# A change to a kernel

A Trainium2 kernel in raw Bass. Each change is traced through the code before it is run; then its result is given, and at the end why.

## The inputs

From the reference program:

~~~python
kernel_name = 'mk_gnn_ffn_d1_gnn_r8_c2fb29'
~~~

The reference program's inputs, by name, type and shape:

~~~text
x: float32 [6250, 256]
src: int32 [100000]
dst: int32 [100000]
node_vec: float32 [6250]
L0_gnn_W_deg: float32 [64]
L0_gnn_b_deg: float32 [64]
L0_gnn_W_bet: float32 [64]
L0_gnn_b_bet: float32 [64]
L0_gnn_W_clo: float32 [64]
L0_gnn_b_clo: float32 [64]
L0_gnn_W_eig: float32 [64]
L0_gnn_b_eig: float32 [64]
L0_gnn_W1: float32 [256, 256]
L0_gnn_b1: float32 [256]
L0_gnn_W2: float32 [256, 256]
L0_gnn_b2: float32 [256]
L0_ffn_gamma: float32 [256]
L0_ffn_beta: float32 [256]
L0_ffn_Wr: float32 [256, 8]
L0_ffn_br: float32 [8]
L0_ffn_W1: float32 [8, 256, 512]
L0_ffn_b1: float32 [8, 512]
L0_ffn_W2: float32 [8, 512, 256]
L0_ffn_b2: float32 [8, 256]
~~~

## The kernel

This version passes the check below. Parts that the changes do not touch are left out, as marked.

~~~python
from contextlib import ExitStack
import concourse.bass as bass
from concourse import mybir
ALU = mybir.AluOpType
ACT = mybir.ActivationFunctionType
AX_X = mybir.AxisListType.X
F32 = mybir.dt.float32
F32R = mybir.dt.float32r
BF16 = mybir.dt.bfloat16
I32 = mybir.dt.int32
U32 = mybir.dt.uint32
P = 128
LN_EPS = 1e-5
LO = 64
OH_TILES = 16
GROUP = 7
RINGS = 5
TILE = 256
U_SLOT = 10
ROUTE_SLOT = 15
PLACE_SLOT = 18
GNN_LOADS = 15
SIGNALS = """
    dst_in small_in gnn_in zeroed numbers consts prep_done spare_sent bias_moved rows_zeroed
    beta_bc_ready w1_in b1_in b2_in mix_ps mix_copied mix_ready wrg_ready
    w2_high w2_low onehot onehot_used degree sqrt_in sqrt_out feats_ready feat_kept
    pool_step dve_step
    hid_ps hid_ready gnn_ps x1_ready stats_ready var_ready std_ready norm_ready
    u_ready ut_ps ut_ready logit_ps logits_read mask_ready pos_ps dest_ready fill_ready table_ready
    pads_sent wcur_high wcur_low0 wcur_low1
    xt_ps xn_ready xth_ready xt_ready lead_step lead_ready tanh_ready weight_ready h_ps h_ready hth_first hth_second htl_ready
    y_ps yb_ready y_ready y_sent carried
""".split()
def later(s, d):
    return not isinstance(s, int) or s >= d
def gnn_ffn_kernel(nc, x, dst, node_vec, g_wdeg, g_bdeg, g_wbet, g_bbet, g_wclo, g_bclo, g_weig, g_beig,
                   g_w1, g_b1, g_w2, g_b2, gamma, beta, wr, br, w1, b1, w2, b2, out):
    N, D = x.shape
    E, _, H = w1.shape
    n_edges = dst.shape[0]
    KD, KH = D // P, H // P
    EW = KD * H
    TILES = -(-N // P)
    TAIL = N - (TILES - 1) * P
    GROUPS = TILES // GROUP
    assert GROUPS * GROUP == TILES and RINGS < GROUPS <= RINGS + 2 and D == 256 and H == 512 and E == 8
    assert KH * D == EW
    NPAD = TILES * P
    HI = NPAD // LO
    EP = 125
    ECOLS = n_edges // EP
    CHUNKS = ECOLS // OH_TILES
    assert EP * ECOLS == n_edges and CHUNKS * OH_TILES == ECOLS and CHUNKS == 6 * E + 2
    REGION = NPAD + TILE
    ROW = D + 3
    SLOT_TILES = (2 * N + E * (TILE - 1)) // TILE
    SPARE_AT = E * REGION
    assert SLOT_TILES % 4 == 0
    with ExitStack() as ctx:
        def sb(name, shape, dt):
            return ctx.enter_context(nc.sbuf_tensor(name, shape, dt))
        def sem(name):
            return ctx.enter_context(nc.semaphore(name))
        ctx.enter_context(nc.allow_low_precision(reason="sums of row numbers are exact integers in float32"))
        ctx.enter_context(nc.allow_non_contiguous_dma(reason="a few short vectors are laid over partitions"))
        feat_dram = nc.dram_tensor("feat_dram", (5, NPAD), F32).ap()
        routed = nc.dram_tensor("routed", (SPARE_AT + TILE, ROW), F32).ap()
# ... lines 68 to 80 left out
        fill = sb("fill", [P, E], F32)
        regions = sb("regions", [P, E], F32)
        slot_no = sb("slot_no", [P, SLOT_TILES], F32)
        slot_e = sb("slot_e", [P, SLOT_TILES], F32)
        slot_ei = sb("slot_ei", [P, SLOT_TILES], I32)
        slot_row = sb("slot_row", [P, SLOT_TILES], I32)
        pad_rows = sb("pad_rows", [P, 2, ROW], F32)
        zeros = pad_rows[:, 0, 0:D]
        fence = sb("fence", [P, 1], F32)
        xg = sb("xg", [P, 2, 2, ROW], F32)
# ... lines 91 to 113 left out
        both = sb("both", [P, 2 * GROUP + 1, E], BF16)
        posE = sb("posE", [P, GROUP, E], F32)
        m1 = sb("m1", [P, GROUP], F32)
        m2 = sb("m2", [P, GROUP], F32)
        r1 = sb("r1", [P, GROUP], F32)
        r2 = sb("r2", [P, GROUP], F32)
        valid = sb("valid", [P, 1], F32)
        dest = sb("dest", [P, RINGS, 2, GROUP], U32)
        pad_at = sb("pad_at", [P, E], I32)
        cnt_i = sb("cnt_i", [P, E], I32)
        ntile_i = sb("ntile_i", [P, E], I32)
        ntile = sb("ntile", [P, E], F32)
        cum = sb("cum", [P, 2, 4 + E], F32)
        jump = sb("jump", [P, E], F32)
        ARENA = 13184
        arena = sb("arena", [P, ARENA], F32)
        def view(at, words):
            assert at + words <= ARENA
            return arena[:, at:at + words]
        RW = GROUP * ROW
        ring = [view(r * RW, RW).rearrange("p (j r) -> p j r", r=ROW) for r in range(RINGS)]
# ... lines 135 to 156 left out
        def hist(words):
            used[0] += words
            assert used[0] <= at_feat + 12 * LO
            return view(used[0] - words, words)
# ... lines 161 to 168 left out
        lo_i = view(at_dst + ECOLS, ECOLS).bitcast(I32)
        hi_i = view(at_dst - ECOLS, ECOLS).bitcast(I32)
        at_b2 = 3 * RW
        at_cmp = at_gt
        assert at_b2 + E * D <= RINGS * RW
        ybuf = view(0, 4 * D).rearrange("p (b h d) -> p b h d", b=2, h=2)
        xn = view(4 * D, 2 * KD * TILE).rearrange("p (b k n) -> p b k n", b=2, k=KD)
        b2_bc = view(at_b2, E * D)
        cmp_a = view(at_cmp, SLOT_TILES * E).rearrange("p (s e) -> p s e", e=E)
        cmp_b = view(at_cmp + SLOT_TILES * E, SLOT_TILES * E).rearrange("p (s e) -> p s e", e=E)
        slot_f = view(at_cmp + 2 * SLOT_TILES * E, SLOT_TILES)
        bank = [ctx.enter_context(nc.psum_tensor(f"bank{i}", [P, 512], F32)) for i in range(8)]
        S = {}
# ... lines 182 to 186 left out
        sent = [sem(f"s_sent{r}") for r in range(RINGS)]
        stage_w2 = [sem(f"s_stage_w2_{b}") for b in range(2)]
        xg_in = [sem(f"s_xg_in{r}") for r in range(2)]
        block = ctx.enter_context(nc.Block())
        w2_dram = w2.rearrange("e (k p) d -> e p k d", p=P)
        def node_parts(dram, first, count):
            whole = count if first + count < TILES else count - 1
            parts = [(P, slice(0, whole), dram[first * P:(first + whole) * P, :].rearrange("(j p) d -> p j d", p=P))]
            if whole < count:
                parts.append((TAIL, whole, dram[(first + whole) * P:N, :]))
            return parts
        FIRST_PART = 4
        def store_of(t):
            g, j = divmod(t, GROUP)
            return (0, 16 * g + 16) if j < FIRST_PART else (1, 16 * g + (16 if g + 1 < GROUPS else 32))
        def u_tiles(slot):
            found = []
            for g in range(GROUPS):
                n = slot - GROUP * g - U_SLOT
                if 0 <= n < (GROUP + 1) // 2:
                    found += [GROUP * g + j for j in (2 * n, 2 * n + 1) if j < GROUP]
            return found
        LAST_SLOT = GROUP * (GROUPS - 1) + PLACE_SLOT
        @block.sync
        def _(sp):
# ... lines 212 to 237 left out
            def load_x(g):
                for rows, j, part in node_parts(x, GROUP * g, GROUP):
                    sp.dma_start(ring[g % RINGS][0:rows, j, 0:D], part).then_inc(x_in[g % RINGS], 16)
            def load_features(g):
                sp.dma_start(feat[0:5, g % 2, :], feat_dram[:, g * GROUP * P:(g + 1) * GROUP * P]).then_inc(feat_in[g % 2], 16)
            load_x(0)
            with sp.Fori(1, E // 2) as i:
                for b in range(2):
                    sp.wait_ge(S["w2_low"], 2 * i + b - 1)
                    sp.dma_start(stage[b].rearrange("p (k d) -> p k d", k=KH),
                                 w2_dram[bass.ds(2 * i + b, 1)].rearrange("a p k d -> p (a k) d")).then_inc(stage_w2[b], 16)
            sp.wait_ge(S["feats_ready"], 1)
            sp.dma_start(feat_dram.rearrange("f (h l) -> h f l", l=LO), fw[:, 0:5, :]).then_inc(S["feat_kept"], 16)
            load_x(1)
            sp.wait_ge(S["feat_kept"], 16)
            sp.wait_ge(S["prep_done"], 1)
            load_features(0)
            load_features(1)
            for g in range(2, RINGS):
                load_x(g)
            for g in range(GROUPS):
                for q, (first, count) in enumerate(((0, FIRST_PART), (FIRST_PART, GROUP - FIRST_PART))):
                    sp.wait_ge(S["x1_ready"], GROUP * g + first + count)
                    for rows, j, part in node_parts(out[0:N, :], GROUP * g + first, count):
                        src = ring[g % RINGS][0:rows, first + j, 0:D] if isinstance(j, int) else \
# ... lines 263 to 267 left out
                if g >= 3 and g + 2 < GROUPS:
                    sp.wait_ge(sent[g - 3], 32 * GROUP)
                    load_x(g + 2)
            sp.wait_ge(sent[3], 32 * GROUP)
            sp.wait_ge(sent[4], 32 * GROUP)
            sp.dma_start(b2_bc, b2.rearrange("e d -> (e d)").rearrange("(a n) -> a n", a=1).to_broadcast([P, E * D])).then_inc(S["b2_in"], 16)
            sp.wait_ge(S["fill_ready"], 1)
            for e in range(E):
                row = sp.value_load(pad_at[0:1, e:e + 1], min_val=0, max_val=SPARE_AT - TILE)
                sp.dma_start(routed[bass.ds(row, TILE), :].rearrange("(p h) r -> p h r", h=2), pad_rows[:]).then_inc(S["pads_sent"], 16)
            def load_slot(s, b):
                row = sp.value_load(slot_row[0:1, bass.ds(s, 1)], min_val=0, max_val=SPARE_AT)
                sp.dma_start(xg[:, b, :, :], routed[bass.ds(row, TILE), :].rearrange("(p h) r -> p h r", h=2)).then_inc(xg_in[b], 16)
            sp.wait_ge(S["table_ready"], 1)
            for r in range(RINGS):
                sp.wait_ge(sent[r], 32 * GROUP * len(range(r, GROUPS, RINGS)))
            sp.wait_ge(S["pads_sent"], 16 * E)
            sp.wait_ge(S["spare_sent"], 16)
            load_slot(0, 0)
            load_slot(1, 1)
            with sp.Fori(1, SLOT_TILES // 2) as i:
                for b in range(2):
                    sp.wait_ge(S["weight_ready"], 2 * i + b - 1)
                    sp.wait_ge(S["xt_ps"], 2 * i + b - 1)
                    load_slot(2 * i + b, b)
            sp.wait_ge(S["y_sent"], 32 * SLOT_TILES)
            for t in (TILES - GROUP, TILES - 1):
                q, count = store_of(t)
                sp.wait_ge(x1_kept[q], count)
            sp.wait_ge(S["rows_zeroed"], 16)
        @block.gpsimd
        def _(pool):
            steps = [0]
            def then(ins):
                steps[0] += 1
                ins.then_inc(S["pool_step"], 1)
                pool.wait_ge(S["pool_step"], steps[0])
# ... lines 305 to 313 left out
            then(pool.memset(pad_rows[:, :, D + 1], -1.0))
            pool.memset(fence[:], 0.0).then_inc(S["zeroed"], 1)
            pool.wait_ge(S["small_in"], 32)
            for k in range(KD):
                pool.tensor_copy(beta_bc[:, k, :], gb[:, 1, k:k + 1].to_broadcast([P, P])).then_inc(S["beta_bc_ready"], 1)
            with pool.Fori(0, E // 2) as i:
                for b in range(2):
# ... lines 321 to 348 left out
            pool.wait_ge(S["bias_moved"], 64)
            pool.memset(fence[:], 0.0).then_inc(S["consts"], 1)
            pool.wait_ge(S["mix_copied"], 2)
            pool.tensor_tensor(mix[0:5, :], mix[0:5, :], mix_bias, ALU.add).then_inc(S["mix_ready"], 1)
            then(pool.tensor_tensor(br_bc[:], br_bc[:], br_raw[:], ALU.add))
            pool.wait_ge(S["consts"], 1)
            pool.memset(fence[:], 0.0).then_inc(S["prep_done"], 1)
            for g in range(GROUPS):
                pool.wait_ge(S["dest_ready"], g + 1)
                for j in range(GROUP):
                    rows = TAIL if GROUP * g + j == TILES - 1 else P
                    for k in range(2):
                        pool.indirect_dma_start(
                            out=routed[:, :], out_offset=bass.IndirectOffsetOnAxis(dest[0:rows, g % RINGS, k, j:j + 1], 0),
                            in_=ring[g % RINGS][0:rows, j, :], in_offset=None).then_inc(sent[g % RINGS], 16)
            pool.wait_ge(S["prep_done"], 1)
            pool.memset(fence[:], 0.0).then_inc(S["carried"], 1)
            def carry_waits(n):
                pool.wait_ge(S["carried"], n)
                pool.tensor_tensor(fence[:], fence[:], fence[:], ALU.add).then_inc(S["carried"], 1)
            def send_y(s, q, n):
                pool.wait_ge(S["y_ready"], 2 * s + 2)
                if later(s, 1):
                    pool.wait_ge(S["y_sent"], 32 * s)
                carry_waits(n)
                for h in range(2):
                    pool.indirect_dma_start(out=out[:, :], out_offset=bass.IndirectOffsetOnAxis(y_row[:, q, h:h + 1], 0),
                                            in_=ybuf[:, q % 2, h, :], in_offset=None,
                                            compute_op=ALU.add).then_inc(S["y_sent"], 16)
            def low_weights(s, b, n):
                pool.wait_ge(S["wcur_high"], s + 1)
                carry_waits(n)
                e = pool.value_load(slot_ei[0:1, bass.ds(s, 1)], min_val=0, max_val=E - 1)
                pool.tensor_tensor(w1cur[:, b, 1, H:EW], w1r[:, bass.ds(e * EW + H, H)], w1cur[:, b, 0, H:EW].bitcast(F32),
                                   ALU.subtract).then_inc(S["wcur_low1"], 1)
            pool.wait_ge(S["w1_in"], 16 * KD)
            pool.wait_ge(S["table_ready"], 1)
            for t in (TILES - GROUP, TILES - 1):
                q, count = store_of(t)
                pool.wait_ge(x1_kept[q], count)
            pool.wait_ge(S["rows_zeroed"], 16)
            for s in range(4):
                low_weights(s, s % 2, s + 1)
            for q in range(4):
                send_y(q, q, 2 * q + 5)
                low_weights(q + 4, q % 2, 2 * q + 6)
            with pool.Fori(1, SLOT_TILES // 4 - 1) as i:
                for q in range(4):
                    send_y(4 * i + q, q, 8 * i + 2 * q + 5)
# ... lines 398 to 401 left out
        def _(act):
            with act.Fori(0, E // 2) as i:
                for b in range(2):
                    act.wait_ge(stage_w2[b], 16 * i + 16)
                    act.copy(w2h[:, bass.ds((2 * i + b) * EW, EW)], stage[b]).then_inc(S["w2_high"], 1)
            act.wait_ge(S["small_in"], 32)
            act.wait_ge(S["gnn_in"], 16 * GNN_LOADS)
# ... lines 409 to 415 left out
            for slot in range(LAST_SLOT):
                for t in u_tiles(slot - 1):
                    act.wait_ge(S["ut_ps"], t + 1)
                    if t >= 2:
                        act.wait_ge(S["logit_ps"], t - 1)
                    act.copy(u_t[:, t % 2, :, :],
                             bank[2 + t % 2][:, 0:KD * P].rearrange("p (k n) -> p k n", k=KD)).then_inc(S["ut_ready"], 1)
# ... lines 423 to 440 left out
            def affine(s, b):
                act.wait_ge(S["xt_ps"], s + 1)
                if later(s, 2):
                    act.wait_ge(S["xt_ready"], s - 1)
                for k in range(KD):
                    act.activation(xn[:, b, k, :], bank[b][:, k * TILE:(k + 1) * TILE], ACT.Identity,
                                   bias=gb[:, 1, k:k + 1], scale=gb[:, 0, k:k + 1]).then_inc(S["xn_ready"], 1)
            def tanh(s, b):
                act.wait_ge(S["lead_ready"], s + 1)
                if later(s, 2):
                    act.wait_ge(S["weight_ready"], s - 1)
                act.activation(half_tanh[:, b, :], lead[:, b, 1, :], ACT.Tanh, scale=0.5).then_inc(S["tanh_ready"], 1)
            def high_weights(s, b, e):
                if later(s, 2):
                    act.wait_ge(S["h_ps"], KH * (s - 1))
                act.copy(w1cur[:, b, 0, :], w1r[:, bass.ds(e * EW, EW)]).then_inc(S["wcur_high"], 1)
            def gelu(s, b, m):
                act.wait_ge(S["h_ps"], KH * s + m // 2 * 2 + 2)
                if later(s, 2):
                    act.wait_ge(S["htl_ready"], 2 * (s - 1))
                act.activation(hbuf[:, b, m, :], bank[2 + 2 * b + m // 2][:, (m % 2) * TILE:(m % 2 + 1) * TILE], ACT.Gelu,
                               bias=b1cur[:, b, m:m + 1]).then_inc(S["h_ready"], 1)
            def high_h(s, b):
                act.wait_ge(S["h_ready"], KH * s + 2)
                if later(s, 2):
                    act.wait_ge(S["y_ps"], 2 * (s - 1))
                act.copy(hth[:, b, 0:2, :], hbuf[:, b, 0:2, :]).then_inc(S["hth_first"], 1)
            def scale_y(s, q):
                act.wait_ge(S["yb_ready"], s + 1)
                for h in range(2):
                    act.activation(ybuf[:, q % 2, h, :], ybuf[:, q % 2, h, :], ACT.Copy,
                                   scale=weight[:, q, h:h + 1]).then_inc(S["y_ready"], 1)
            def expert_step(s, q, to_come=4):
                b = q % 2
                gelu(s, b, 0)
                gelu(s, b, 1)
                high_h(s, b)
                gelu(s, b, 2)
                if to_come > 1:
                    affine(s + 1, 1 - b)
                gelu(s, b, 3)
                if to_come > 1:
                    tanh(s + 1, 1 - b)
                if later(s, 2):
                    scale_y(s - 2, (q - 2) % 4)
                if to_come > 2:
                    e = act.value_load(slot_ei[0:1, bass.ds(s + 2, 1)], min_val=0, max_val=E - 1)
                    high_weights(s + 2, b, e)
            act.wait_ge(S["table_ready"], 1)
            act.wait_ge(S["w1_in"], 16 * KD)
            for s in range(2):
                e = act.value_load(slot_ei[0:1, s:s + 1], min_val=0, max_val=E - 1)
                high_weights(s, s, e)
            tanh(0, 0)
            affine(0, 0)
# ... lines 496 to 505 left out
        def _(dve):
            steps = [0]
            def then(ins):
                steps[0] += 1
                ins.then_inc(S["dve_step"], 1)
                dve.wait_ge(S["dve_step"], steps[0])
            dve.wait_ge(S["dst_in"], 16)
            dve.tensor_scalar(hi_i[0:EP, :], dst_i[0:EP, :], 6, None, ALU.logical_shift_right).then_inc(S["dve_step"], 1)
            dve.tensor_scalar(lo_i[0:EP, :], dst_i[0:EP, :], LO - 1, None, ALU.bitwise_and).then_inc(S["dve_step"], 1)
            steps[0] += 2
            dve.wait_ge(S["dve_step"], 2)
# ... lines 517 to 521 left out
            def onehots(c, b):
                cols = bass.ds(c * OH_TILES, OH_TILES)
                dve.tensor_tensor(oh_hi[0:EP, b, :, :], dst_hi[0:EP, cols].unsqueeze(1).to_broadcast([EP, HI, OH_TILES]),
                                  num_hi[0:EP, :, :], ALU.is_equal)
                dve.tensor_tensor(oh_lo[0:EP, b, :, :], dst_lo[0:EP, cols].unsqueeze(1).to_broadcast([EP, LO, OH_TILES]),
                                  num_lo[0:EP, :, :], ALU.is_equal).then_inc(S["onehot"], 1)
# ... lines 528 to 551 left out
            def norm(g):
                if g:
                    dve.wait_ge(S["norm_ready"], g)
                dve.wait_ge(S["stats_ready"], GROUP * (g + 1))
                for j in range(GROUP):
                    last = dve.bn_aggr(mv[:, j, :], stats[:, g % 2, j, :])
                then(last)
                dve.tensor_scalar(rt[:, 0, :], mv[:, :, 1], 1.0 + LN_EPS, LN_EPS * LN_EPS, ALU.mult, ALU.add).then_inc(S["var_ready"], 1)
            def refine(g):
                dve.wait_ge(S["std_ready"], g + 1)
                then(dve.reciprocal(rt[:, 2, :], rt[:, 1, :]))
                then(dve.tensor_tensor(rt[:, 3, :], rt[:, 2, :], rt[:, 2, :], ALU.mult))
                then(dve.tensor_tensor(rt[:, 3, :], rt[:, 3, :], rt[:, 0, :], ALU.mult))
                then(dve.tensor_scalar(rt[:, 3, :], rt[:, 3, :], -0.5, 1.5, ALU.mult, ALU.add))
                then(dve.tensor_tensor(rstd[:, g % RINGS, :], rt[:, 3, :], rt[:, 2, :], ALU.mult))
                dve.scalar_tensor_tensor(nmean[:, g % RINGS, :], mv[:, :, 0], -1.0, rstd[:, g % RINGS, :],
                                         ALU.mult, ALU.mult).then_inc(S["norm_ready"], 1)
            wide = [P, GROUP, E]
            rev_b = rev[:, :].unsqueeze(1).to_broadcast(wide)
            def best_of(of, best, rank, onehot):
                then(dve.tensor_reduce(best[:], of[:], AX_X, ALU.max))
                then(dve.tensor_tensor(eqm[:], of[:], best[:, :].unsqueeze(2).to_broadcast(wide), ALU.is_equal))
                then(dve.tensor_tensor(eqm[:], eqm[:], rev_b, ALU.mult))
                then(dve.tensor_reduce(rank[:], eqm[:], AX_X, ALU.max))
                then(dve.tensor_tensor(onehot[:], rev_b, rank[:, :].unsqueeze(2).to_broadcast(wide), ALU.is_equal))
            def route_first(g):
                dve.wait_ge(S["logit_ps"], GROUP * (g + 1))
                dve.tensor_tensor(lg[:], bank[0][:, 0:GROUP * E].rearrange("p (j e) -> p j e", e=E),
                                  br_bc[:, :].unsqueeze(1).to_broadcast(wide), ALU.add).then_inc(S["logits_read"], 1)
                dve.wait_ge(S["logits_read"], g + 1)
                best_of(lg, m1, r1, oh1)
            def route_second(g):
                then(dve.scalar_tensor_tensor(lg2[:], oh1[:], -3e38, lg[:], ALU.mult, ALU.add))
                best_of(lg2, m2, r2, oh2)
            def route_mask(g):
                if g == GROUPS - 1:
                    dve.tensor_scalar(oh1[:, GROUP - 1, :], oh1[:, GROUP - 1, :], valid[:], None, ALU.mult)
                    then(dve.tensor_scalar(oh2[:, GROUP - 1, :], oh2[:, GROUP - 1, :], valid[:], None, ALU.mult))
                dve.tensor_tensor(both[:, GROUP:2 * GROUP, :], oh1[:], oh2[:], ALU.add).then_inc(S["mask_ready"], 1)
                r = g % RINGS
                dve.tensor_copy(ring[r][:, :, D], node_id[:, g * GROUP:(g + 1) * GROUP])
                dve.tensor_scalar(ring[r][:, :, D + 1], r1[:], -1.0, float(E), ALU.mult, ALU.add)
                dve.tensor_tensor(ring[r][:, :, D + 2], m1[:], m2[:], ALU.subtract)
            def route_places(g):
                r = g % RINGS
                dve.wait_ge(S["pos_ps"], g + 1)
                then(dve.tensor_tensor(posE[:], bank[1][:, 0:GROUP * E].rearrange("p (j e) -> p j e", e=E),
                                       fill[:, :].unsqueeze(1).to_broadcast(wide), ALU.add))
                dve.tensor_tensor(oh1[:], oh1[:], posE[:], ALU.mult)
                then(dve.tensor_tensor(oh2[:], oh2[:], posE[:], ALU.mult))
                dve.tensor_tensor(fill[:], fill[:], bank[1][:, GROUP * E:(GROUP + 1) * E], ALU.add)
                dve.tensor_reduce(dest[:, r, 0, :], oh1[:], AX_X, ALU.add)
                dve.tensor_reduce(dest[:, r, 1, :], oh2[:], AX_X, ALU.add).then_inc(S["dest_ready"], 1)
            dve.wait_ge(S["prep_done"], 1)
            dve.tensor_scalar(valid[:], node_id[:, 0:1], float(TAIL), None, ALU.is_lt)
            ROUTING = ((ROUTE_SLOT, route_first), (ROUTE_SLOT + 1, route_second), (ROUTE_SLOT + 2, route_mask),
                       (PLACE_SLOT, route_places))
            for slot in range(1, LAST_SLOT + 1):
                if slot <= TILES:
                    t = slot - 1
                    g, j = divmod(t, GROUP)
                    if j == 0:
                        dve.wait_ge(x_in[g % RINGS], 16 if g < RINGS else 32 if g + 1 < GROUPS else 48)
                    dve.wait_ge(S["gnn_ps"], t + 1)
                    xr = ring[g % RINGS][:, j, 0:D]
                    dve.tensor_tensor(xr, xr, bank[6 + t % 2][:, 0:D], ALU.add).then_inc(S["x1_ready"], 1)
                    dve.wait_ge(S["x1_ready"], t + 1)
                    dve.bn_stats(stats[:, g % 2, j, :], xr).then_inc(S["stats_ready"], 1)
# ... lines 620 to 622 left out
                    if slot == GROUP * g + GROUP + 1:
                        refine(g)
                for g in range(GROUPS):
                    for at, part in ROUTING:
                        if slot == GROUP * g + at:
                            part(g)
            dve.wait_ge(S["dest_ready"], GROUPS)
            dve.tensor_copy(pad_at[:], fill[:]).then_inc(S["fill_ready"], 1)
            then(dve.tensor_tensor(jump[:], fill[:], regions[:], ALU.subtract))
            then(dve.tensor_scalar(cnt_i[:], jump[:], float(TILE - 1), None, ALU.add))
            dve.memset(cum[:], 0.0)
            then(dve.tensor_scalar(ntile_i[:], cnt_i[:], 8, None, ALU.logical_shift_right))
            then(dve.tensor_copy(ntile[:], ntile_i[:]))
            then(dve.tensor_copy(cum[:, 0, 4:4 + E], ntile[:]))
            for n, d in enumerate((1, 2, 4)):
                then(dve.tensor_tensor(cum[:, (n + 1) % 2, 4:4 + E], cum[:, n % 2, 4:4 + E],
                                       cum[:, n % 2, 4 - d:4 + E - d], ALU.add))
            then(dve.tensor_scalar(jump[:], ntile[:], -float(TILE), float(REGION), ALU.mult, ALU.add))
            table = [P, SLOT_TILES, E]
            then(dve.tensor_tensor(cmp_a, slot_no[:, :].unsqueeze(2).to_broadcast(table),
                                   cum[:, 1, 4:4 + E].unsqueeze(1).to_broadcast(table), ALU.is_ge))
            dve.tensor_reduce(slot_e[:], cmp_a, AX_X, ALU.add)
            then(dve.tensor_tensor(cmp_b, cmp_a, jump[:, :].unsqueeze(1).to_broadcast(table), ALU.mult))
            dve.tensor_scalar(slot_ei[:], slot_e[:], float(E - 1), None, ALU.min)
            then(dve.tensor_reduce(slot_f, cmp_b, AX_X, ALU.add))
            then(dve.scalar_tensor_tensor(slot_f, slot_no[:], float(TILE), slot_f, ALU.mult, ALU.add))
            dve.tensor_scalar(slot_row[:], slot_f, float(SPARE_AT), None, ALU.min).then_inc(S["table_ready"], 1)
            def leads(s, b, in_count):
                dve.wait_ge(xg_in[b], in_count)
                if later(s, 2):
                    dve.wait_ge(S["tanh_ready"], s - 1)
                e1, gap = xg[:, b, :, D + 1], xg[:, b, :, D + 2]
                dve.scalar_tensor_tensor(lead[:, b, 0, :], e1, slot_e[:, bass.ds(s, 1)], gap,
                                         ALU.is_equal, ALU.mult).then_inc(S["lead_step"], 1)
                dve.wait_ge(S["lead_step"], s + 1)
                dve.scalar_tensor_tensor(lead[:, b, 1, :], lead[:, b, 0, :], 2.0, gap, ALU.mult, ALU.subtract).then_inc(S["lead_ready"], 1)
            def low_weights(s, b, e):
                if later(s, 2):
                    dve.wait_ge(S["h_ready"], KH * (s - 1))
                dve.tensor_copy(b1cur[:, b, :], b1t[:, bass.ds(e * KH, KH)])
                dve.wait_ge(S["wcur_high"], s + 1)
                dve.tensor_tensor(w1cur[:, b, 1, 0:H], w1r[:, bass.ds(e * EW, H)], w1cur[:, b, 0, 0:H].bitcast(F32),
                                  ALU.subtract).then_inc(S["wcur_low0"], 1)
            def split_x(s, b):
                dve.wait_ge(S["xn_ready"], KD * s + KD)
                if later(s, 2):
                    dve.wait_ge(S["h_ps"], KH * (s - 1))
                dve.tensor_copy(xth[:, b, :, :], xn[:, b, :, :]).then_inc(S["xth_ready"], 1)
                dve.wait_ge(S["xth_ready"], s + 1)
                dve.tensor_tensor(xtl[:, b, :, :], xn[:, b, :, :], xth[:, b, :, :].bitcast(F32),
                                  ALU.subtract).then_inc(S["xt_ready"], 1)
            def split_h(s, b, half):
                m = slice(2 * half, 2 * half + 2)
                if half:
                    dve.wait_ge(S["h_ready"], KH * s + KH)
                    if later(s, 2):
                        dve.wait_ge(S["y_ps"], 2 * (s - 1))
                    dve.tensor_copy(hth[:, b, m, :], hbuf[:, b, m, :]).then_inc(S["hth_second"], 1)
                dve.wait_ge(S["hth_second" if half else "hth_first"], s + 1)
                dve.tensor_tensor(htl[:, b, m, :], hbuf[:, b, m, :], hth[:, b, m, :].bitcast(F32),
                                  ALU.subtract).then_inc(S["htl_ready"], 1)
            def softmax(s, q):
                if later(s, 4):
                    dve.wait_ge(S["y_sent"], 32 * (s - 3))
                dve.tensor_copy(y_row[:, q, :], xg[:, q % 2, :, D])
                dve.wait_ge(S["tanh_ready"], s + 1)
                if later(s, 4):
                    dve.wait_ge(S["y_ready"], 2 * (s - 3))
                dve.tensor_scalar(weight[:, q, :], half_tanh[:, q % 2, :], 0.5, 0.5, ALU.mult, ALU.add).then_inc(S["weight_ready"], 1)
            def bias_y(s, q, e):
                dve.wait_ge(S["y_ps"], 2 * s + 2)
                dve.wait_ge(S["weight_ready"], s + 1)
                if later(s, 2):
                    dve.wait_ge(S["y_sent"], 32 * (s - 1))
                b = q % 2
                dve.tensor_tensor(ybuf[:, b, :, :], bank[6 + b][:, :].rearrange("p (h d) -> p h d", h=2),
                                  b2_bc[:, bass.ds(e * D, D)].unsqueeze(1).to_broadcast([P, 2, D]),
                                  ALU.add).then_inc(S["yb_ready"], 1)
            def expert_step(s, q, next_in, last=False):
                b = q % 2
                if later(s, 2):
                    e = dve.value_load(slot_ei[0:1, bass.ds(s - 2, 1)], min_val=0, max_val=E - 1)
                    bias_y(s - 2, (q - 2) % 4, e)
                if not last:
                    e = dve.value_load(slot_ei[0:1, bass.ds(s + 1, 1)], min_val=0, max_val=E - 1)
                    leads(s + 1, 1 - b, next_in)
                    low_weights(s + 1, 1 - b, e)
                split_h(s, b, 0)
                if not last:
                    split_x(s + 1, 1 - b)
                split_h(s, b, 1)
                if not last:
                    softmax(s + 1, (q + 1) % 4)
            dve.wait_ge(S["w1_in"], 16 * KD)
            dve.wait_ge(S["b1_in"], 16 * KH)
            dve.wait_ge(S["table_ready"], 1)
            e = dve.value_load(slot_ei[0:1, 0:1], min_val=0, max_val=E - 1)
            low_weights(0, 0, e)
            leads(0, 0, 16)
            softmax(0, 0)
            split_x(0, 0)
            for r in range(RINGS):
                dve.wait_ge(sent[r], 32 * GROUP * len(range(r, GROUPS, RINGS)))
            dve.wait_ge(S["b2_in"], 16)
            for q in range(4):
                expert_step(q, q, 16 * ((q + 1) // 2 + 1))
            with dve.Fori(1, SLOT_TILES // 4 - 1) as i:
                for q in range(4):
                    expert_step(4 * i + q, q, 32 * i + 16 * ((q + 1) // 2 + 1))
# ... lines 732 to 739 left out
        def _(pe):
# ... lines 741 to 743 left out
            def count(c, b):
                pe.wait_ge(S["onehot"], c + 1)
                for t in range(OH_TILES):
                    mm = pe.matmul(bank[0][0:HI, 0:LO], oh_hi[0:EP, b, :, t], oh_lo[0:EP, b, :, t], start=False, stop=False)
                mm.then_inc(S["onehot_used"], 1)
# ... lines 749 to 765 left out
            def hidden(t):
                g, j = divmod(t, GROUP)
                if j == 0:
                    pe.wait_ge(feat_in[g % 2], 16 * (g // 2 + 1))
                if t >= 2:
                    pe.wait_ge(S["hid_ready"], t - 1)
                for k in range(KD):
                    mm = pe.matmul(bank[4 + t % 2][:, k * P:(k + 1) * P], mix[0:5, k * P:(k + 1) * P],
                                   feat[0:5, g % 2, j * P:(j + 1) * P], start=True, stop=True)
                mm.then_inc(S["hid_ps"], 1)
            def gnn_out(t):
                pe.wait_ge(S["hid_ready"], t + 1)
                if t >= 2:
                    pe.wait_ge(S["x1_ready"], t - 1)
                o = bank[6 + t % 2][:, 0:D]
                pe.matmul(o, three[:, :], b2g, start=True, stop=False)
                for k in range(KD):
                    mm = pe.matmul(o, g_t[:, t % 2, k, :], w2g[:, k, :], start=False, stop=(k == KD - 1))
                mm.then_inc(S["gnn_ps"], 1)
            def turn_u(t):
                g, j = divmod(t, GROUP)
                pe.wait_ge(S["u_ready"], t + 1)
                if t >= 2:
                    pe.wait_ge(S["ut_ready"], t - 1)
                for k in range(KD):
                    mm = pe.transpose(bank[2 + t % 2][:, k * P:(k + 1) * P], ring[g % RINGS][:, j, k * P:(k + 1) * P], ident[:, :])
                mm.then_inc(S["ut_ps"], 1)
            def logits(t):
                g, j = divmod(t, GROUP)
                pe.wait_ge(S["ut_ready"], t + 1)
                if j == 0 and g:
                    pe.wait_ge(S["logits_read"], g)
                for k in range(KD):
                    mm = pe.matmul(bank[0][:, j * E:(j + 1) * E], u_t[:, t % 2, k, :], wr_g[:, k, :],
                                   start=(k == 0), stop=(k == KD - 1))
                mm.then_inc(S["logit_ps"], 1)
            def places(g):
                pe.wait_ge(S["mask_ready"], g + 1)
                m = both[:, :, :].rearrange("p j e -> p (j e)")
                for d in range(GROUP + 1):
                    mm = pe.matmul(bank[1][:, 0:(GROUP + 1) * E], (ones if d else below)[:, :],
                                   m[:, (GROUP - d) * E:(2 * GROUP + 1 - d) * E], start=(d == 0), stop=(d == GROUP))
                mm.then_inc(S["pos_ps"], 1)
# ... lines 809 to 823 left out
            def turn_x(s, b, in_count):
                pe.wait_ge(xg_in[b], in_count)
                if later(s, 2):
                    pe.wait_ge(S["xt_ready"], s - 1)
                for h in range(2):
                    for k in range(KD):
                        mm = pe.transpose(bank[b][:, k * TILE + h * P:k * TILE + (h + 1) * P],
                                          xg[:, b, h, k * P:(k + 1) * P], ident[:, :])
                mm.then_inc(S["xt_ps"], 1)
# ... lines 833 to 846 left out
            def layer2(s, b):
                e = pe.value_load(slot_ei[0:1, bass.ds(s, 1)], min_val=0, max_val=E - 1)
                pe.wait_ge(S["htl_ready"], 2 * s + 2)
                if later(s, 2):
                    pe.wait_ge(S["yb_ready"], s - 1)
                for h in range(2):
                    o = bank[6 + b][:, h * D:(h + 1) * D]
                    tok = slice(h * P, (h + 1) * P)
                    for k in range(KH):
                        high = w2h[:, bass.ds(e * EW + k * D, D)]
                        low = w2l[:, bass.ds(e * EW + k * D, D)]
                        pe.matmul(o, hth[:, b, k, tok], high, start=(k == 0), stop=False)
                        pe.matmul(o, hth[:, b, k, tok], low, start=False, stop=False)
                        mm = pe.matmul(o, htl[:, b, k, tok], high, start=False, stop=(k == KH - 1))
                    mm.then_inc(S["y_ps"], 1)
            def expert_step(s, q, next_in, last=False):
                b = q % 2
                layer1(s, b)
                if not last:
                    turn_x(s + 1, 1 - b, next_in)
                if later(s, 1):
                    layer2(s - 1, 1 - b)
            pe.wait_ge(S["table_ready"], 1)
            turn_x(0, 0, 16)
            for q in range(2):
                expert_step(q, q, 16 * ((q + 1) // 2 + 1))
            with pe.Fori(1, SLOT_TILES // 2 - 1) as i:
                for q in range(2):
                    expert_step(2 * i + q, q, 16 * i + 16 * ((q + 1) // 2 + 1))
# ... lines 876 to 879 left out
_INS = ["x", "dst", "node_vec", "L0_gnn_W_deg", "L0_gnn_b_deg", "L0_gnn_W_bet", "L0_gnn_b_bet", "L0_gnn_W_clo",
        "L0_gnn_b_clo", "L0_gnn_W_eig", "L0_gnn_b_eig", "L0_gnn_W1", "L0_gnn_b1", "L0_gnn_W2", "L0_gnn_b2",
        "L0_ffn_gamma", "L0_ffn_beta", "L0_ffn_Wr", "L0_ffn_br", "L0_ffn_W1", "L0_ffn_b1", "L0_ffn_W2", "L0_ffn_b2"]
def kernel(**inputs):
# ... lines 884 to 889 left out
    for name in _INS:
        a = _np.ascontiguousarray(inputs[name])
        arrays[f"in_{name}_dram"] = a
        args.append(nc.dram_tensor(f"in_{name}_dram", a.shape, _mybir.dt.from_np(a.dtype), kind="ExternalInput").ap())
    n, d = inputs["x"].shape
    args.append(nc.dram_tensor("out_0_dram", (n + TILE, d), _mybir.dt.float32, kind="ExternalOutput").ap())
# ... lines 896 to 899 left out
~~~

## The check

Each version is built for the chip and then run in the instruction-level simulator with its race detector on. The run must end, and the outputs must be finite and agree with the reference within bounds. A version can fail by a data race, a semaphore race, a deadlock, NaN or inf, wrong values, a read of memory that it has not written, or a refusal by the build. The simulator fills memory that was never written with NaN and refuses most reads of bytes that still belong to an earlier tile.

## Change 1, to the kernel above

~~~diff
--- before.py
+++ after.py
@@ -26,7 +26,7 @@
     w2_high w2_low onehot onehot_used degree sqrt_in sqrt_out feats_ready feat_kept
     pool_step dve_step
     hid_ps hid_ready gnn_ps x1_ready stats_ready var_ready std_ready norm_ready
-    u_ready ut_ps ut_ready logit_ps logits_read mask_ready pos_ps dest_ready fill_ready table_ready
+    u_ready ut_ps ut_ready logit_ps logits_read mask_ready pos_ps dest_ready fill_ready early_table late_table
     pads_sent wcur_high wcur_low0 wcur_low1
     xt_ps xn_ready xth_ready xt_ready lead_step lead_ready tanh_ready weight_ready h_ps h_ready hth_first hth_second htl_ready
     y_ps yb_ready y_ready y_sent carried
@@ -55,7 +55,8 @@
     ROW = D + 3
     SLOT_TILES = (2 * N + E * (TILE - 1)) // TILE
     SPARE_AT = E * REGION
-    assert SLOT_TILES % 4 == 0
+    EARLY = (2 * (N - TAIL - (GROUP - 1) * P) - E * (TILE - 1)) // TILE
+    assert SLOT_TILES % 4 == 0 and EARLY % 2 == 0
     with ExitStack() as ctx:
         def sb(name, shape, dt):
             return ctx.enter_context(nc.sbuf_tensor(name, shape, dt))
@@ -117,6 +118,7 @@
         m2 = sb("m2", [P, GROUP], F32)
         r1 = sb("r1", [P, GROUP], F32)
         r2 = sb("r2", [P, GROUP], F32)
+        start = sb("start", [P, 1], F32)
         valid = sb("valid", [P, 1], F32)
         dest = sb("dest", [P, RINGS, 2, GROUP], U32)
         pad_at = sb("pad_at", [P, E], I32)
@@ -125,6 +127,7 @@
         ntile = sb("ntile", [P, E], F32)
         cum = sb("cum", [P, 2, 4 + E], F32)
         jump = sb("jump", [P, E], F32)
+        early = sb("early", [P, E + 1], F32)
         ARENA = 13184
         arena = sb("arena", [P, ARENA], F32)
         def view(at, words):
@@ -172,7 +175,7 @@
         at_cmp = at_gt
         assert at_b2 + E * D <= RINGS * RW
         ybuf = view(0, 4 * D).rearrange("p (b h d) -> p b h d", b=2, h=2)
-        xn = view(4 * D, 2 * KD * TILE).rearrange("p (b k n) -> p b k n", b=2, k=KD)
+        xn = view(2 * RW, 2 * KD * TILE).rearrange("p (b k n) -> p b k n", b=2, k=KD)
         b2_bc = view(at_b2, E * D)
         cmp_a = view(at_cmp, SLOT_TILES * E).rearrange("p (s e) -> p s e", e=E)
         cmp_b = view(at_cmp + SLOT_TILES * E, SLOT_TILES * E).rearrange("p (s e) -> p s e", e=E)
@@ -271,25 +274,30 @@
             sp.wait_ge(sent[3], 32 * GROUP)
             sp.wait_ge(sent[4], 32 * GROUP)
             sp.dma_start(b2_bc, b2.rearrange("e d -> (e d)").rearrange("(a n) -> a n", a=1).to_broadcast([P, E * D])).then_inc(S["b2_in"], 16)
+            def load_slot(s, b):
+                row = sp.value_load(slot_row[0:1, bass.ds(s, 1)], min_val=0, max_val=SPARE_AT)
+                sp.dma_start(xg[:, b, :, :], routed[bass.ds(row, TILE), :].rearrange("(p h) r -> p h r", h=2)).then_inc(xg_in[b], 16)
+            def load_slots(first, end):
+                with sp.Fori(first, end) as i:
+                    for b in range(2):
+                        sp.wait_ge(S["weight_ready"], 2 * i + b - 1)
+                        sp.wait_ge(S["xt_ps"], 2 * i + b - 1)
+                        load_slot(2 * i + b, b)
+            sp.wait_ge(S["early_table"], 1)
+            for g in range(RINGS - 1, GROUPS - 1):
+                sp.wait_ge(sent[g % RINGS], 32 * GROUP * (g // RINGS + 1))
+            load_slot(0, 0)
+            load_slot(1, 1)
             sp.wait_ge(S["fill_ready"], 1)
             for e in range(E):
                 row = sp.value_load(pad_at[0:1, e:e + 1], min_val=0, max_val=SPARE_AT - TILE)
                 sp.dma_start(routed[bass.ds(row, TILE), :].rearrange("(p h) r -> p h r", h=2), pad_rows[:]).then_inc(S["pads_sent"], 16)
-            def load_slot(s, b):
-                row = sp.value_load(slot_row[0:1, bass.ds(s, 1)], min_val=0, max_val=SPARE_AT)
-                sp.dma_start(xg[:, b, :, :], routed[bass.ds(row, TILE), :].rearrange("(p h) r -> p h r", h=2)).then_inc(xg_in[b], 16)
-            sp.wait_ge(S["table_ready"], 1)
-            for r in range(RINGS):
-                sp.wait_ge(sent[r], 32 * GROUP * len(range(r, GROUPS, RINGS)))
+            load_slots(1, EARLY // 2)
+            sp.wait_ge(S["late_table"], 1)
+            sp.wait_ge(sent[(GROUPS - 1) % RINGS], 64 * GROUP)
             sp.wait_ge(S["pads_sent"], 16 * E)
             sp.wait_ge(S["spare_sent"], 16)
-            load_slot(0, 0)
-            load_slot(1, 1)
-            with sp.Fori(1, SLOT_TILES // 2) as i:
-                for b in range(2):
-                    sp.wait_ge(S["weight_ready"], 2 * i + b - 1)
-                    sp.wait_ge(S["xt_ps"], 2 * i + b - 1)
-                    load_slot(2 * i + b, b)
+            load_slots(EARLY // 2, SLOT_TILES // 2)
             sp.wait_ge(S["y_sent"], 32 * SLOT_TILES)
             for t in (TILES - GROUP, TILES - 1):
                 q, count = store_of(t)
@@ -353,7 +361,9 @@
             then(pool.tensor_tensor(br_bc[:], br_bc[:], br_raw[:], ALU.add))
             pool.wait_ge(S["consts"], 1)
             pool.memset(fence[:], 0.0).then_inc(S["prep_done"], 1)
-            for g in range(GROUPS):
+            pool.wait_ge(S["prep_done"], 1)
+            pool.memset(fence[:], 0.0).then_inc(S["carried"], 1)
+            def scatter(g):
                 pool.wait_ge(S["dest_ready"], g + 1)
                 for j in range(GROUP):
                     rows = TAIL if GROUP * g + j == TILES - 1 else P
@@ -361,8 +371,8 @@
                         pool.indirect_dma_start(
                             out=routed[:, :], out_offset=bass.IndirectOffsetOnAxis(dest[0:rows, g % RINGS, k, j:j + 1], 0),
                             in_=ring[g % RINGS][0:rows, j, :], in_offset=None).then_inc(sent[g % RINGS], 16)
-            pool.wait_ge(S["prep_done"], 1)
-            pool.memset(fence[:], 0.0).then_inc(S["carried"], 1)
+            for g in range(GROUPS - 1):
+                scatter(g)
             def carry_waits(n):
                 pool.wait_ge(S["carried"], n)
                 pool.tensor_tensor(fence[:], fence[:], fence[:], ALU.add).then_inc(S["carried"], 1)
@@ -382,13 +392,15 @@
                 pool.tensor_tensor(w1cur[:, b, 1, H:EW], w1r[:, bass.ds(e * EW + H, H)], w1cur[:, b, 0, H:EW].bitcast(F32),
                                    ALU.subtract).then_inc(S["wcur_low1"], 1)
             pool.wait_ge(S["w1_in"], 16 * KD)
-            pool.wait_ge(S["table_ready"], 1)
+            pool.wait_ge(S["early_table"], 1)
+            for s in range(4):
+                if s == 2:
+                    scatter(GROUPS - 1)
+                low_weights(s, s % 2, s + 1)
             for t in (TILES - GROUP, TILES - 1):
                 q, count = store_of(t)
                 pool.wait_ge(x1_kept[q], count)
             pool.wait_ge(S["rows_zeroed"], 16)
-            for s in range(4):
-                low_weights(s, s % 2, s + 1)
             for q in range(4):
                 send_y(q, q, 2 * q + 5)
                 low_weights(q + 4, q % 2, 2 * q + 6)
@@ -486,7 +498,7 @@
                 if to_come > 2:
                     e = act.value_load(slot_ei[0:1, bass.ds(s + 2, 1)], min_val=0, max_val=E - 1)
                     high_weights(s + 2, b, e)
-            act.wait_ge(S["table_ready"], 1)
+            act.wait_ge(S["early_table"], 1)
             act.wait_ge(S["w1_in"], 16 * KD)
             for s in range(2):
                 e = act.value_load(slot_ei[0:1, s:s + 1], min_val=0, max_val=E - 1)
@@ -602,6 +614,38 @@
                 dve.tensor_tensor(fill[:], fill[:], bank[1][:, GROUP * E:(GROUP + 1) * E], ALU.add)
                 dve.tensor_reduce(dest[:, r, 0, :], oh1[:], AX_X, ALU.add)
                 dve.tensor_reduce(dest[:, r, 1, :], oh2[:], AX_X, ALU.add).then_inc(S["dest_ready"], 1)
+            def table(first, end):
+                n = end - first
+                size = [P, n, E]
+                then(dve.tensor_tensor(jump[:], fill[:], regions[:], ALU.subtract))
+                then(dve.tensor_scalar(cnt_i[:], jump[:], float(TILE - 1) if first else 0.0, None, ALU.add))
+                dve.memset(cum[:], 0.0)
+                then(dve.tensor_scalar(ntile_i[:], cnt_i[:], 8, None, ALU.logical_shift_right))
+                then(dve.tensor_copy(ntile[:], ntile_i[:]))
+                if first:
+                    then(dve.tensor_tensor(ntile[:], ntile[:], early[:, 0:E], ALU.subtract))
+                then(dve.tensor_copy(cum[:, 0, 4:4 + E], ntile[:]))
+                for k, d in enumerate((1, 2, 4)):
+                    then(dve.tensor_tensor(cum[:, (k + 1) % 2, 4:4 + E], cum[:, k % 2, 4:4 + E],
+                                           cum[:, k % 2, 4 - d:4 + E - d], ALU.add))
+                then(dve.tensor_scalar(jump[:], ntile[:], -float(TILE), float(REGION), ALU.mult, ALU.add))
+                if first:
+                    then(dve.tensor_tensor(ntile[:], early[:, 1:E + 1], early[:, 0:E], ALU.subtract))
+                    then(dve.scalar_tensor_tensor(jump[:], ntile[:], float(TILE), jump[:], ALU.mult, ALU.add))
+                then(dve.tensor_tensor(cmp_a[:, 0:n, :], slot_no[:, 0:n].unsqueeze(2).to_broadcast(size),
+                                       cum[:, 1, 4:4 + E].unsqueeze(1).to_broadcast(size), ALU.is_ge))
+                dve.tensor_reduce(slot_e[:, first:end], cmp_a[:, 0:n, :], AX_X, ALU.add)
+                then(dve.tensor_tensor(cmp_b[:, 0:n, :], cmp_a[:, 0:n, :], jump[:, :].unsqueeze(1).to_broadcast(size), ALU.mult))
+                dve.tensor_scalar(slot_ei[:, first:end], slot_e[:, first:end], float(E - 1), None, ALU.min)
+                then(dve.tensor_reduce(slot_f[:, 0:n], cmp_b[:, 0:n, :], AX_X, ALU.add))
+                then(dve.scalar_tensor_tensor(slot_f[:, 0:n], slot_no[:, 0:n], float(TILE), slot_f[:, 0:n], ALU.mult, ALU.add))
+                if first:
+                    then(dve.tensor_scalar(start[:], early[:, 0:1], float(TILE), None, ALU.mult))
+                    return dve.tensor_scalar(slot_row[:, first:end], slot_f[:, 0:n], start[:], float(SPARE_AT), ALU.add, ALU.min)
+                dve.memset(early[:], 0.0)
+                then(dve.tensor_scalar(cum[:, 0, 3:4 + E], cum[:, 1, 3:4 + E], float(end), None, ALU.min))
+                then(dve.tensor_tensor(early[:, 0:E], cum[:, 0, 4:4 + E], cum[:, 0, 3:3 + E], ALU.subtract))
+                return dve.tensor_copy(slot_row[:, first:end], slot_f[:, 0:n])
             dve.wait_ge(S["prep_done"], 1)
             dve.tensor_scalar(valid[:], node_id[:, 0:1], float(TAIL), None, ALU.is_lt)
             ROUTING = ((ROUTE_SLOT, route_first), (ROUTE_SLOT + 1, route_second), (ROUTE_SLOT + 2, route_mask),
@@ -626,27 +670,12 @@
                     for at, part in ROUTING:
                         if slot == GROUP * g + at:
                             part(g)
+                    if g == GROUPS - 2 and slot == GROUP * g + PLACE_SLOT:
+                        dve.wait_ge(S["dest_ready"], GROUPS - 1)
+                        table(0, EARLY).then_inc(S["early_table"], 1)
             dve.wait_ge(S["dest_ready"], GROUPS)
             dve.tensor_copy(pad_at[:], fill[:]).then_inc(S["fill_ready"], 1)
-            then(dve.tensor_tensor(jump[:], fill[:], regions[:], ALU.subtract))
-            then(dve.tensor_scalar(cnt_i[:], jump[:], float(TILE - 1), None, ALU.add))
-            dve.memset(cum[:], 0.0)
-            then(dve.tensor_scalar(ntile_i[:], cnt_i[:], 8, None, ALU.logical_shift_right))
-            then(dve.tensor_copy(ntile[:], ntile_i[:]))
-            then(dve.tensor_copy(cum[:, 0, 4:4 + E], ntile[:]))
-            for n, d in enumerate((1, 2, 4)):
-                then(dve.tensor_tensor(cum[:, (n + 1) % 2, 4:4 + E], cum[:, n % 2, 4:4 + E],
-                                       cum[:, n % 2, 4 - d:4 + E - d], ALU.add))
-            then(dve.tensor_scalar(jump[:], ntile[:], -float(TILE), float(REGION), ALU.mult, ALU.add))
-            table = [P, SLOT_TILES, E]
-            then(dve.tensor_tensor(cmp_a, slot_no[:, :].unsqueeze(2).to_broadcast(table),
-                                   cum[:, 1, 4:4 + E].unsqueeze(1).to_broadcast(table), ALU.is_ge))
-            dve.tensor_reduce(slot_e[:], cmp_a, AX_X, ALU.add)
-            then(dve.tensor_tensor(cmp_b, cmp_a, jump[:, :].unsqueeze(1).to_broadcast(table), ALU.mult))
-            dve.tensor_scalar(slot_ei[:], slot_e[:], float(E - 1), None, ALU.min)
-            then(dve.tensor_reduce(slot_f, cmp_b, AX_X, ALU.add))
-            then(dve.scalar_tensor_tensor(slot_f, slot_no[:], float(TILE), slot_f, ALU.mult, ALU.add))
-            dve.tensor_scalar(slot_row[:], slot_f, float(SPARE_AT), None, ALU.min).then_inc(S["table_ready"], 1)
+            table(EARLY, SLOT_TILES).then_inc(S["late_table"], 1)
             def leads(s, b, in_count):
                 dve.wait_ge(xg_in[b], in_count)
                 if later(s, 2):
@@ -715,14 +744,13 @@
                     softmax(s + 1, (q + 1) % 4)
             dve.wait_ge(S["w1_in"], 16 * KD)
             dve.wait_ge(S["b1_in"], 16 * KH)
-            dve.wait_ge(S["table_ready"], 1)
+            dve.wait_ge(S["late_table"], 1)
             e = dve.value_load(slot_ei[0:1, 0:1], min_val=0, max_val=E - 1)
             low_weights(0, 0, e)
             leads(0, 0, 16)
             softmax(0, 0)
             split_x(0, 0)
-            for r in range(RINGS):
-                dve.wait_ge(sent[r], 32 * GROUP * len(range(r, GROUPS, RINGS)))
+            dve.wait_ge(sent[0], 64 * GROUP)
             dve.wait_ge(S["b2_in"], 16)
             for q in range(4):
                 expert_step(q, q, 16 * ((q + 1) // 2 + 1))
@@ -866,7 +894,7 @@
                     turn_x(s + 1, 1 - b, next_in)
                 if later(s, 1):
                     layer2(s - 1, 1 - b)
-            pe.wait_ge(S["table_ready"], 1)
+            pe.wait_ge(S["dest_ready"], GROUPS)
             turn_x(0, 0, 16)
             for q in range(2):
                 expert_step(q, q, 16 * ((q + 1) // 2 + 1))
~~~

### Trace

1. Hunks, in order.
- The semaphore list replaces `table_ready` with `early_table` and `late_table`.
- `EARLY` and its evenness assert are added.
- New tiles are `start` [P,1] and `early` [P,E+1].
- `xn` moves from arena word `4 * D` to `2 * RW`.
- SP: slots 0 and 1 load after `early_table` and the waits of `range(RINGS - 1, GROUPS - 1)`. The pads follow, then loads up to EARLY, then the late waits and the remaining loads.
- Pool: the `carried` memset moves up, the last scatter moves between two `low_weights`, and the `x1_kept`/`rows_zeroed` waits move down.
- ACT waits on `early_table`.
- DVE: `table(first, end)` runs twice, and the wait on every `sent[r]` becomes `sent[0]` only.
- PE waits on `dest_ready` at GROUPS.

2. Sizes. `GROUPS` is 6 or 7 by the assert. With 7, TILES = 49, N lies in 6145..6272, and SLOT_TILES is 56 for N of 6148 and up, divisible by 4. With 6, divisibility leaves only N of 5249 to 5251, and EARLY would be 6920 // 256 = 27, which is odd. With 7, `N - TAIL` = 6144, less 768 is 5376, doubled is 10752, less 2040 is 8712, and 8712 // 256 = 34, which is even. So the working shape is GROUPS = 7, EARLY = 34, SLOT_TILES = 56, RW = 1813. The 6-group case is excluded from N directly: the printed `x` has 6250 rows, so TILES = 49; the evenness assert refuses it too.

3. Early table: is every one of slots 0..33 a full tile? After group 5 there are 10752 routed rows. The sum of floors is at least 8712/256 = 34.03, so at least 35 tiles. Each slot's row is e*REGION + (slot − cum of earlier experts)*256, all below `fill`. The scan goes 0→1, 1→0, 0→1, so the result is in `cum[:, 1]`, and its word 3 is zero from the memset. Clipping at 34 and differencing gives the tiles used per expert. `early[:, E]` stays 0 from the memset.

4. Late table. `ntile` = ceil(count/256) − early. The jump sum over earlier experts is e*REGION − 256*cum + 256*(early_e − early_0), and `start` adds 256*early_0 back. That gives expert e's region plus (early_e + local) tiles. Past the eighth expert the row is at least SPARE_AT and is clipped by `float(SPARE_AT)` with `ALU.min`. There are 22 late slots, and total tiles are at most 56. The pointer scalar `start[:]` is a legal [P,1] fp32 operand. The values hold.

5. Table scratch. `cmp_a` lies at `at_gt`, the place of `at_gt` data read by the GNN. The early table runs at slot 7*5 + 18 = 53, and DVE has met `gnn_ps` 49 at slot 49, so `g_t` is no longer read. What lies after it within 930 words is in left-out lines. `u_t`, still live at slots 53 to 57, cannot be placed, so no claim is made.

6. PE start. `turn_x(0, 0, 16)` writes `bank[0]`, and `turn_x(1, ...)` writes `bank[1]`. The last read of bank 0 is `route_first(6)`. The last reads of bank 1 are the `posE` and `fill` additions, ahead of the reduce that increments `dest_ready` on the same FIFO engine. PE's `slot_ei` loads for s of 34 and up follow `htl_ready`, which DVE raises after the late table.

7. Deadlock. Pool waits `early_table`, does `low_weights(0)` and `(1)` on `wcur_high` 1 and 2, then scatters group 6. ACT gives those two after its slot loop, which needs no `sent[1]` of group 6. DVE's late table needs only `dest_ready` 7. `wcur_high` 3 needs `h_ps` of slot 0, which needs `xg_in[0]` and `late_table`, not group 6's data. SP's loop at i = 1 waits `weight_ready` 1 and `xt_ps` 1, which arrive. At its last early trip, i = 16, it loads slots 32 and 33. Then it waits `sent[1]` at 448, which the scatter of group 6 raises. No cycle.

8. Do early reads of `routed` cross group 6's scatter or the pads? Slots 0..33 lie wholly below group 5's `fill`, while group 6 writes from that `fill` upward and the pads from the final one. The rows are disjoint.

9. Removed waits. Formerly SP waited `sent[r]` for r = 0..4 before `load_slot(0, 0)`. Now `for g in range(RINGS - 1, GROUPS - 1)` gives g = 4 and 5: `sent[4]` at 224 and `sent[0]` at 448. Earlier on SP, `if g >= 3 and g + 2 < GROUPS` gives g = 3 and 4, thus `sent[0]` and `sent[1]` at 224, and then `sent[3]` and `sent[4]` at 224 stand before `b2_bc`. Who waits `sent[2]`? Ring 2 serves group 2 only, so no x reload waits on it. DVE's former loop over all r is now `sent[0]`. Pool's printed lines never wait on it. Lines 263 to 267 on SP are left out, between the store's source and the reload test, so a wait there would be unseen.

10. What depends on `sent[2]`? First, `load_slot(0, 0)` reads rows of `routed` that may have been written by group 2's scatter: slot 0 holds the first 256 rows of an expert, which come from early groups. Second, `xn` now occupies words 3626..4649, all inside ring 2 (3626..5438), the source `ring[g % RINGS][0:rows, j, :]` of group 2's 14 scatters. ACT's `affine(0, 0)` writes it after `xt_ps` 1, which leads back to `xg_in[0]`, SP, and the waits of step 9.

11. Could `sent[3]` or `sent[4]` stand in for `sent[2]`? All are on Pool's queue, later in issue order. The Trainium skill's page "DMA: Bandwidth & Descriptors" says a DMA reading bytes that an earlier one writes must wait on that earlier DMA's completion semaphore, and that the same engine or queue is not a substitute. It also says that a strongly ordered increment lands after earlier writes of its own SDMA engine, and that SWDGE posts from all 16 engines. That makes stale data unlikely on silicon, but the stated author's rule is the semaphore, and the only one naming group 2's scatters is unwaited.

12. Other rings. `ybuf` (words 0..1023, ring 0) is covered by `sent[0]` 448. `b2_bc` starts at 5439, in rings 3 and 4, covered by SP's two waits. Group 6 in ring 1 is overlaid by nothing now.

13. Weighing. The table arithmetic, the slot order and the Pool rearrangement hold. The fault found is the lost wait on `sent[2]`: group 2's scatters are ordered neither with the slot loads from `routed` nor with ACT's writes of `xn` over ring 2. The forecast is a data race. It fails to appear only if one queue's later completions are counted as ordering earlier transfers, or if an unseen line waits.

Verdict before the run: it fails with a data race (chance of passing: 33 in 100).

### Result

The version passed the check.

## Why change 1 passed

A near version failed with a data race:

~~~text
RaceCondition: Single-core race (core 0)
READ(fill) without proper synchronization with prior op WRITE(fill) which is DVE instruction #443, but this READ is only synchronized with DVE instructions through #442.
Prior Instruction I-3070 : DVE TensorTensor wait:S[s_dve_step]>=130 out=[dt.float32@fill_set:[[8, 128], [1, 8]]] in=[dt.float32@fill_set:[[8, 128], [1, 8]], dt.float32@bank1_set+56:[[512, 128], [1, 8]]] op=AluOpType.add 
Current Instruction I-3073 : DVE TensorTensor out=[dt.float32@jump_set:[[8, 128], [1, 8]]] in=[dt.float32@fill_set:[[8, 128], [1, 8]], dt.float32@regions_set:[[8, 128], [1, 8]]] op=AluOpType.subtract  update:S[s_dve_step]++1
~~~

From that version to this one:

~~~diff
--- before.py
+++ after.py
@@ -672,4 +672,5 @@
                             part(g)
                     if g == GROUPS - 2 and slot == GROUP * g + PLACE_SLOT:
+                        dve.wait_ge(S["dest_ready"], GROUPS - 1)
                         table(0, EARLY).then_inc(S["early_table"], 1)
             dve.wait_ge(S["dest_ready"], GROUPS)
~~~

The easiest place to break is the new call of `table(0, EARLY)` straight after `route_places(5)` on DVE. That part ends with the `fill[:]` addition, which increments nothing, and two reductions into `dest`, the second with `then_inc(S["dest_ready"], 1)`. The first instruction of `table` reads `fill[:]`.

Without `dve.wait_ge(S["dest_ready"], GROUPS - 1)`, the checker reports exactly this pair. I-3070 writes `fill`, I-3073 reads it into `jump`, and the read is synchronized only through #442 while the write is #443. With the wait, `dest_ready` at 6 is met only by the reduction issued after the addition on the same FIFO engine, so the addition is covered. The late call has the same guard in `dve.wait_ge(S["dest_ready"], GROUPS)`, which also guarded the single table of the passing kernel.

The deciding rule, from the message, is that DVE issue order alone does not order a write before a later read. The Trainium skill's VectorE page likewise says the pipeline drain does not make such a read safe, but that one intervening DVE op removed the staleness it measured. Two reductions intervene here, so harm on a chip is unlikely (not run).

The trace in hindsight. Steps 11 and 13 went wrong; the waits counted in step 9, the overlap found in step 10 and the rings of step 12 hold. The two steps demanded a printed wait on `sent[2]` and treated its absence as a race. SP waits for `sent[0]` at 448, the whole total of groups 0 and 5, and Pool issues group 5's scatters after group 2's.

Step 11 had the needed facts: SWDGE posts from all 16 engines, and each strongly ordered increment lands after earlier writes of its engine. Together they mean that the full count covers group 2's writes, and hence its reads of ring 2. The step set these aside for the page's general advice to wait on the earlier DMA's own semaphore. The advice and the mechanism pull apart here; the pass fits the mechanism as far as the checker goes, and settles nothing for the chip.

No step visited the `fill[:]` read at the head of `table`: step 3 used its value without asking what ordered it after the unsignalled addition. The wait on `dest_ready` just above the call closes that.

To carry over. When a computation is moved to directly follow its producer on the same VectorE queue, check that a semaphore wait covers the last write of each operand it reads. Before calling a dropped SWDGE wait a race, check whether the full count of a later DMA on that queue already covers the earlier one.
